# A change to a kernel

A Trainium2 kernel in Tile. Each change is traced through the code before it is run; then its result is given, and at the end why.

## The inputs

The reference program's inputs, by name, type and shape:

~~~text
L0_attn_hidden_states: float32 [4, 256, 512]
L0_attn_Wq: float32 [4096, 512]
L0_attn_bq: float32 [4096]
L0_attn_Wk: float32 [1024, 512]
L0_attn_bk: float32 [1024]
L0_attn_Wv: float32 [1024, 512]
L0_attn_bv: float32 [1024]
L0_attn_Wo: float32 [512, 4096]
L0_attn_M: float32 [8, 128, 128]
L0_attn_z: float32 [8, 128]
L0_ffn_W_base: float32 [512, 512]
L0_ffn_b_base: float32 [512]
L0_ffn_W_router: float32 [8, 512]
L0_ffn_A: float32 [8, 16, 512]
L0_ffn_B: float32 [8, 512, 16]
L1_attn_in_proj_w: float32 [18560, 512]
L1_attn_conv_w: float32 [10240, 1, 4]
L1_attn_conv_b: float32 [10240]
L1_attn_dt_bias: float32 [128]
L1_attn_A_log: float32 [128]
L1_attn_D: float32 [128]
L1_attn_norm_w: float32 [8192]
L1_attn_out_proj_w: float32 [512, 8192]
L1_ffn_W_up: float32 [512, 512]
L1_ffn_gate_w: float32 [4, 512]
L1_ffn_expert_bias: float32 [4]
L1_ffn_lora_A: float32 [4, 8, 512]
L1_ffn_lora_B: float32 [4, 512, 8]
~~~

## The kernel

This version passes the check below.

~~~python
from contextlib import ExitStack
import concourse.bass as bass
import concourse.tile as tile
from concourse import mybir
from concourse.masks import make_identity, make_lower_triangular, make_upper_triangular
from concourse._compat import with_exitstack
F32 = mybir.dt.float32
AF = mybir.ActivationFunctionType
ALU = mybir.AluOpType
AX = mybir.AxisListType
P = 128
NTOK = 1024
DM = 512
KT = DM // P
NT = NTOK // P
NKV = 8
NG = 4
NB = 4
SEQ = 256
NPAIR = 64
NGRP = 8
PPG = NPAIR // NGRP
INTER = 8192
TAPS = 4
PER_OUT = 4
T_GATE, T_X, T_B, T_C, T_DT = 0, 64, 128, 136, 144
@with_exitstack
def model_kernel(ctx: ExitStack, tc: tile.TileContext, a: dict, out: bass.AP):
    nc = tc.nc
    const = ctx.enter_context(tc.tile_pool(name="const", bufs=1))
    small = ctx.enter_context(tc.tile_pool(name="small", bufs=3))
    winp = ctx.enter_context(tc.tile_pool(name="winp", bufs=2))
    woutp = ctx.enter_context(tc.tile_pool(name="woutp", bufs=2))
    dram = ctx.enter_context(tc.tile_pool(name="dram", bufs=1, space=bass.MemoryType.DRAM))
    x = []
    acc = const.tile([P, NT, DM], F32, tag="acc", name="acc")
    x_d = dram.tile([NTOK, DM], F32, tag="x_d", name="x_d")
    xnT = const.tile([P, KT, NTOK], F32, tag="xnT", name="xnT")
    ident = const.tile([P, P], F32, tag="ident", name="ident")
    make_identity(nc, ident)
    tri_le = const.tile([P, P], F32, tag="tri_le", name="tri_le")
    make_upper_triangular(nc, tri_le)
    tri_gt = const.tile([P, P], F32, tag="tri_gt", name="tri_gt")
    make_lower_triangular(nc, tri_gt, diag=False)
    ones = const.tile([P, 1], F32, tag="ones", name="ones")
    nc.vector.memset(ones, 1.0)
    eps = const.tile([P, 1], F32, tag="eps", name="eps")
    nc.vector.memset(eps, 1e-5)
    rank = const.tile([P, 8], F32, tag="rank", name="rank")
    for e in range(8):
        nc.vector.memset(rank[:, e : e + 1], float(8 - e))
    def toks(t):
        return slice(t * P, (t + 1) * P)
    def flat(ps):
        return ps.rearrange("p a b -> p (a b)")
    def chunks(ap):
        return ap.rearrange("p (b c l) -> p b c l", c=2, l=P)
    def mm_features(ps, w, nfeat=KT):
        for n in range(2):
            for k in range(nfeat):
                nc.tensor.matmul(
                    ps[:, n, :],
                    lhsT=w[:, k, :],
                    rhs=xnT[:, k, n * 512 : (n + 1) * 512],
                    start=(k == 0),
                    stop=(k == nfeat - 1),
                )
    def layernorm(t, psum, xnp):
        st = small.tile([P, 6], F32, tag="ln_st", name=f"ln_st{t}")
        nc.vector.bn_stats(st, x[t])
        mv = small.tile([P, 2], F32, tag="ln_mv", name=f"ln_mv{t}")
        nc.vector.bn_aggr(mv, st)
        sd = small.tile([P, 1], F32, tag="ln_sd", name=f"ln_sd{t}")
        nc.scalar.activation(sd, mv[:, 1:2], AF.Sqrt, bias=eps, scale=1.0)
        rs = small.tile([P, 1], F32, tag="ln_rs", name=f"ln_rs{t}")
        nc.vector.reciprocal(rs, sd)
        xn = xnp.tile([P, DM], F32, tag="xn", name=f"xn{t}")
        nc.vector.tensor_scalar(xn, x[t], mv[:, 0:1], rs, ALU.subtract, ALU.mult)
        ps = psum.tile([P, 512], F32, tag="mm1", name=f"ln_ps{t}")
        for k in range(KT):
            nc.tensor.transpose(ps[:, toks(k)], xn[:, toks(k)], ident)
        nc.scalar.copy(xnT[:, :, toks(t)], ps.rearrange("p (k t) -> p k t", k=KT))
    def bcast(ap, shape):
        return ap.unsqueeze(len(shape) - 1).to_broadcast(shape)
    def bcast_mid(ap, shape):
        return ap.unsqueeze(1).to_broadcast(shape)
    def first_max(pool, v, E, name):
        sh = [P, NT, E]
        mx = pool.tile([P, NT], F32, tag="fm_mx", name=f"{name}_mx")
        nc.vector.tensor_reduce(mx, v, AX.X, ALU.max)
        sc = pool.tile(sh, F32, tag="fm_sc", name=f"{name}_sc")
        nc.vector.tensor_tensor(sc, v, bcast(mx, sh), ALU.is_equal)
        nc.vector.tensor_tensor(sc, sc, bcast_mid(rank[:, :E], sh), ALU.mult)
        ms = pool.tile([P, NT], F32, tag="fm_ms", name=f"{name}_ms")
        nc.vector.tensor_reduce(ms, sc, AX.X, ALU.max)
        oh = pool.tile(sh, F32, tag="fm_oh", name=f"{name}_oh")
        nc.vector.tensor_tensor(oh, sc, bcast(ms, sh), ALU.is_equal)
        return mx, oh
    def lora_mixture(name, E, R, w_base, w_cat, w_up, route, psum, pool, done):
        ER = E * R
        lg = pool.tile([P, NT, E], F32, tag="lg", name=f"{name}_lg")
        h = pool.tile([P, NT, P], F32, tag="e", name=f"{name}_h")
        if ER < P:
            nc.gpsimd.memset(h, 0.0)
        for t in range(NT):
            ps = psum.tile([P, 512], F32, tag="mm1", name=f"{name}_psl{t}")
            for k in range(KT):
                nc.tensor.matmul(
                    ps[:, : E + ER],
                    lhsT=xnT[:, k, toks(t)],
                    rhs=w_cat[:, k, :],
                    start=(k == 0),
                    stop=(k == KT - 1),
                )
            nc.vector.tensor_copy(lg[:, t, :], ps[:, :E])
            nc.vector.tensor_copy(h[:, t, :ER], ps[:, E : E + ER])
        hT = pool.tile([P, NTOK], F32, tag="sig", name=f"{name}_hT")
        def base(t):
            ps = psum.tile([P, 512], F32, tag="mm1", name=f"{name}_pso{t}")
            for k in range(KT):
                nc.tensor.matmul(
                    ps, lhsT=xnT[:, k, toks(t)], rhs=w_base[:, k, :], start=(k == 0), stop=False
                )
            return ps
        ahead = 3
        held = {t: base(t) for t in range(ahead)}
        cmb = route(lg)
        hv = h[:, :, :ER].rearrange("p t (e r) -> p t e r", r=R)
        nc.vector.tensor_tensor(hv, hv, cmb.unsqueeze(3).to_broadcast([P, NT, E, R]), ALU.mult)
        ps = psum.tile([P, 2, 512], F32, tag="mm2", name=f"{name}_psT")
        for t in range(NT):
            nc.tensor.transpose(flat(ps)[:, toks(t)], h[:, t, :], ident)
        nc.scalar.copy(hT, flat(ps))
        for t in range(NT):
            nc.tensor.matmul(held[t], lhsT=hT[:, toks(t)], rhs=w_up, start=False, stop=True)
            if t + ahead < NT:
                held[t + ahead] = base(t + ahead)
            nc.vector.tensor_tensor(x[t], held.pop(t), x[t], ALU.add)
            done(t)
    with ExitStack() as c0:
        cw = c0.enter_context(tc.tile_pool(name="w0", bufs=1))
        wqp = c0.enter_context(tc.tile_pool(name="wq0", bufs=3))
        stg = c0.enter_context(tc.tile_pool(name="stg0", bufs=2))
        act = c0.enter_context(tc.tile_pool(name="act0", bufs=2))
        xp = c0.enter_context(tc.tile_pool(name="x0", bufs=1))
        psum = c0.enter_context(tc.tile_pool(name="ps0", bufs=2, space=bass.MemoryType.PSUM))
        psum1 = c0.enter_context(tc.tile_pool(name="ps01", bufs=4, space=bass.MemoryType.PSUM))
        class Both:
            @staticmethod
            def tile(shape, dt, tag, name):
                return (psum if tag == "mm2" else psum1).tile(shape, dt, tag=tag, name=name)
        for t in range(NT):
            x.append(xp.tile([P, DM], F32, tag=f"x{t}", name=f"x{t}"))
            nc.sync.dma_start(out=x[t], in_=a["x"][toks(t), :])
        def load_wq(h):
            w = wqp.tile([P, KT, P], F32, tag="wq", name=f"wq{h}")
            nc.sync.dma_start(out=w, in_=a["wq"][h])
            return w
        wq = {h: load_wq(h) for h in range(3)}
        bq = cw.tile([P, NKV], F32, tag="bq", name="bq")
        nc.sync.dma_start(out=bq, in_=a["bq"])
        zz = cw.tile([P, NKV], F32, tag="z", name="z")
        nc.sync.dma_start(out=zz, in_=a["z"])
        mem = cw.tile([P, NKV, P], F32, tag="mem", name="mem")
        nc.sync.dma_start(out=mem, in_=a["M"])
        wo = cw.tile([P, NKV, DM], F32, tag="wo", name="wo")
        for h in range(NKV):
            s = stg.tile([P, NG, DM], F32, tag="wo_s", name=f"wo_s{h}")
            nc.gpsimd.dma_start(out=s, in_=a["wo"][h])
            nc.gpsimd.tensor_tensor(wo[:, h, :], s[:, 0, :], s[:, 1, :], ALU.add)
            nc.gpsimd.tensor_tensor(wo[:, h, :], wo[:, h, :], s[:, 2, :], ALU.add)
            nc.gpsimd.tensor_tensor(wo[:, h, :], wo[:, h, :], s[:, 3, :], ALU.add)
        f0_base = cw.tile([P, KT, DM], F32, tag="f0_base", name="f0_base")
        f0_cat = cw.tile([P, KT, 136], F32, tag="f0_cat", name="f0_cat")
        f0_up = cw.tile([P, DM], F32, tag="f0_up", name="f0_up")
        f0_bias = cw.tile([P, DM], F32, tag="f0_bias", name="f0_bias")
        nc.gpsimd.dma_start(out=f0_cat, in_=a["f0_cat"])
        nc.gpsimd.dma_start(out=f0_base, in_=a["f0_base"])
        nc.gpsimd.dma_start(out=f0_up, in_=a["f0_up"])
        nc.gpsimd.dma_start(out=f0_bias, in_=a["f0_bias"].to_broadcast([P, DM]))
        for t in range(NT):
            layernorm(t, Both, act)
        ret = [cw.tile([P, NTOK], F32, tag=f"ret{h}", name=f"ret{h}") for h in range(NKV)]
        sig, rtok = {}, {}
        def queries(h):
            w = wq.pop(h)
            ps = Both.tile([P, 2, 512], F32, "mm2", f"ps_q{h}")
            mm_features(ps, w)
            if h + 3 < NKV:
                wq[h + 3] = load_wq(h + 3)
            e = act.tile([P, NTOK], F32, tag="e", name=f"e{h}")
            nc.vector.tensor_scalar(e, flat(ps), bq[:, h : h + 1], 0.0, ALU.add, ALU.min)
            s = act.tile([P, NTOK], F32, tag="sig", name=f"sig{h}")
            nc.scalar.activation(s, flat(ps), AF.Relu, bias=bq[:, h : h + 1], scale=1.0)
            nc.scalar.activation(e, e, AF.Exp)
            nc.vector.tensor_tensor(s, s, e, ALU.add)
            sig[h] = s
        def retrieve(h):
            s = sig.pop(h)
            pn = Both.tile([P, 2, 512], F32, "mm2", f"ps_n{h}")
            pd = Both.tile([P, 512], F32, "mm1", f"ps_d{h}")
            for t in range(NT):
                nc.tensor.matmul(
                    pd[:, t : t + 1], lhsT=s[:, toks(t)], rhs=zz[:, h : h + 1], start=True, stop=True
                )
                nc.tensor.matmul(
                    flat(pn)[:, toks(t)], lhsT=s[:, toks(t)], rhs=mem[:, h, :], start=True, stop=True
                )
            rd = small.tile([P, NT], F32, tag="rd", name=f"rd{h}")
            nc.vector.tensor_scalar(rd, pd[:, :NT], 1e-6, None, ALU.add)
            nc.vector.reciprocal(rd, rd)
            r = act.tile([P, NT, P], F32, tag="rtok", name=f"rtok{h}")
            nc.vector.tensor_tensor(
                r, flat(pn).rearrange("p (t e) -> p t e", e=P), bcast(rd, [P, NT, P]), ALU.mult
            )
            rtok[h] = r
        def turn(h):
            r = rtok.pop(h)
            for half in range(2):
                ps = Both.tile([P, 512], F32, "mm1", f"ps_t{h}_{half}")
                for i in range(4):
                    nc.tensor.transpose(ps[:, toks(i)], r[:, half * 4 + i, :], ident)
                nc.scalar.copy(ret[h][:, half * 512 : (half + 1) * 512], ps)
        for i in range(NKV + 2):
            if i < NKV:
                queries(i)
            if 1 <= i <= NKV:
                retrieve(i - 1)
            if i >= 2:
                turn(i - 2)
        for t in range(NT):
            ps = Both.tile([P, 512], F32, "mm1", f"ps_o{t}")
            for h in range(NKV):
                nc.tensor.matmul(
                    ps, lhsT=ret[h][:, toks(t)], rhs=wo[:, h, :], start=(h == 0), stop=(h == NKV - 1)
                )
            nc.vector.tensor_tensor(x[t], ps, x[t], ALU.add)
            if t >= 1:
                layernorm(t - 1, Both, act)
        layernorm(NT - 1, Both, act)
        for t in range(NT):
            nc.gpsimd.tensor_tensor(x[t], x[t], f0_bias, ALU.add)
        def route_top2(lg):
            E = 8
            sh = [P, NT, E]
            mx = act.tile([P, NT], F32, tag="r_mx", name="r_mx")
            nc.vector.tensor_reduce(mx, lg, AX.X, ALU.max)
            p = act.tile(sh, F32, tag="r_p", name="r_p")
            nc.vector.tensor_tensor(p, lg, bcast(mx, sh), ALU.subtract)
            nc.scalar.activation(p, p, AF.Exp)
            sm = act.tile([P, NT], F32, tag="r_sm", name="r_sm")
            nc.vector.tensor_reduce(sm, p, AX.X, ALU.add)
            nc.vector.reciprocal(sm, sm)
            nc.vector.tensor_tensor(p, p, bcast(sm, sh), ALU.mult)
            p1, oh1 = first_max(act, p, E, "top1")
            rest = act.tile(sh, F32, tag="r_rest", name="r_rest")
            nc.vector.scalar_tensor_tensor(rest, oh1, -2.0, p, ALU.mult, ALU.add)
            p2, oh2 = first_max(act, rest, E, "top2")
            tot = act.tile([P, NT], F32, tag="r_tot", name="r_tot")
            nc.vector.tensor_tensor(tot, p1, p2, ALU.add)
            nc.vector.reciprocal(tot, tot)
            nc.vector.tensor_scalar(tot, tot, 2.0, None, ALU.mult)
            cmb = act.tile(sh, F32, tag="r_cmb", name="r_cmb")
            nc.vector.tensor_tensor(cmb, oh1, oh2, ALU.add)
            nc.vector.tensor_tensor(cmb, cmb, p, ALU.mult)
            nc.vector.tensor_tensor(cmb, cmb, bcast(tot, sh), ALU.mult)
            return cmb
        def then_norm(t):
            nc.sync.dma_start(out=x_d[toks(t), :], in_=x[t])
            if t >= 1:
                layernorm(t - 1, Both, act)
        lora_mixture("f0", 8, 16, f0_base, f0_cat, f0_up, route_top2, Both, act, then_norm)
        layernorm(NT - 1, Both, act)
    with ExitStack() as c1:
        cw = c1.enter_context(tc.tile_pool(name="w1", bufs=1))
        psum2 = c1.enter_context(tc.tile_pool(name="ps1", bufs=1, space=bass.MemoryType.PSUM))
        psum1 = c1.enter_context(tc.tile_pool(name="ps11", bufs=2, space=bass.MemoryType.PSUM))
        psumi = c1.enter_context(tc.tile_pool(name="ps1i", bufs=4, space=bass.MemoryType.PSUM))
        class Psum:
            @staticmethod
            def tile(shape, dt, tag, name):
                return {"mm2": psum2, "mm1": psum1, "in": psumi}[tag].tile(shape, dt, tag=tag, name=name)
        wdt = cw.tile([P, KT, P], F32, tag="wdt", name="wdt")
        nc.sync.dma_start(out=wdt, in_=a["win"][T_DT])
        convw = cw.tile([P, 80, TAPS], F32, tag="convw", name="convw")
        nc.sync.dma_start(out=convw, in_=a["convw"])
        convb = cw.tile([P, 80], F32, tag="convb", name="convb")
        nc.sync.dma_start(out=convb, in_=a["convb"])
        normw = cw.tile([P, NPAIR], F32, tag="normw", name="normw")
        nc.sync.dma_start(out=normw, in_=a["normw"])
        dd = cw.tile([P, NPAIR], F32, tag="dd", name="dd")
        nc.sync.dma_start(out=dd, in_=a["D"])
        ssq = cw.tile([P, NTOK], F32, tag="ssq", name="ssq")
        nc.gpsimd.memset(ssq, 0.0)
        dt = cw.tile([P, NT, P], F32, tag="dt", name="dt")
        cs = cw.tile([P, NT, P], F32, tag="cs", name="cs")
        dec = cw.tile([P, NB, P], F32, tag="dec", name="dec")
        cs_d = dram.tile([P, NTOK], F32, tag="cs_d", name="cs_d")
        ecs_d = dram.tile([P, NB * P], F32, tag="ecs_d", name="ecs_d")
        bcp = c1.enter_context(tc.tile_pool(name="bcp", bufs=1))
        b2 = c1.enter_context(tc.tile_pool(name="b2", bufs=2))
        wsp = c1.enter_context(tc.tile_pool(name="wsp", bufs=2))
        snp = c1.enter_context(tc.tile_pool(name="snp", bufs=1))
        b3 = c1.enter_context(tc.tile_pool(name="b3", bufs=3))
        xyp = c1.enter_context(tc.tile_pool(name="xyp", bufs=8))
        def time_steps():
            dtb = cw.tile([P, P], F32, tag="dtb", name="dtb")
            nc.sync.dma_start(out=dtb, in_=a["dt_bias"].to_broadcast([P, P]))
            na = cw.tile([P, P], F32, tag="na", name="na")
            nc.sync.dma_start(out=na, in_=a["A_log"].to_broadcast([P, P]))
            nc.scalar.activation(na, na, AF.Exp)
            ps = Psum.tile([P, 2, 512], F32, "mm2", "ps_dt")
            for t in range(NT):
                for k in range(KT):
                    nc.tensor.matmul(
                        flat(ps)[:, toks(t)],
                        lhsT=xnT[:, k, toks(t)],
                        rhs=wdt[:, k, :],
                        start=(k == 0),
                        stop=(k == KT - 1),
                    )
            sh = [P, NT, P]
            uv = b2.tile([P, 2, NT, P], F32, tag="cst", name="dt_uv")
            v, u = uv[:, 0], uv[:, 1]
            nc.vector.tensor_tensor(
                v, flat(ps).rearrange("p (t h) -> p t h", h=P), bcast_mid(dtb, sh), ALU.add
            )
            nc.scalar.activation(u, v, AF.Abs)
            nc.scalar.activation(u, u, AF.Exp, scale=-1.0)
            rs = b2.tile([P, 2, NT, P], F32, tag="cst", name="dt_rs")
            r, s2 = rs[:, 0], rs[:, 1]
            nc.vector.tensor_scalar(r, u, 2.0, None, ALU.add)
            nc.vector.reciprocal(r, r)
            nc.vector.tensor_tensor(u, u, r, ALU.mult)
            nc.vector.tensor_tensor(s2, u, u, ALU.mult)
            nc.vector.tensor_scalar(r, s2, 1.0 / 15, None, ALU.mult)
            for n in (13, 11, 9, 7, 5, 3):
                nc.vector.scalar_tensor_tensor(r, r, 1.0 / n, s2, ALU.add, ALU.mult)
            nc.vector.scalar_tensor_tensor(r, r, 1.0, u, ALU.add, ALU.mult)
            nc.vector.tensor_scalar(v, v, 0.0, None, ALU.max)
            nc.vector.scalar_tensor_tensor(dt, r, 2.0, v, ALU.mult, ALU.add)
            adt = b2.tile(sh, F32, tag="xdt", name="adt")
            nc.vector.tensor_scalar(na, na, -1.0, None, ALU.mult)
            nc.vector.tensor_tensor(adt, dt, bcast_mid(na, sh), ALU.mult)
            return adt
        def sums(adt):
            ps = Psum.tile([P, 2, 512], F32, "mm2", "ps_cs")
            for n in range(2):
                nc.tensor.matmul(
                    ps[:, n, :],
                    lhsT=tri_le,
                    rhs=adt[:, n * 4 : n * 4 + 4, :],
                    start=True,
                    stop=True,
                )
            nc.scalar.copy(cs, flat(ps).rearrange("p (t h) -> p t h", h=P))
            pr = Psum.tile([P, 512], F32, "mm1", "ps_rev")
            nc.tensor.matmul(
                pr,
                lhsT=tri_gt,
                rhs=adt.rearrange("p (b c) h -> p b c h", c=2)[:, :, 0, :],
                start=True,
                stop=True,
            )
            nc.scalar.activation(dec, pr.rearrange("p (b h) -> p b h", h=P), AF.Exp)
            ps = Psum.tile([P, 2, 512], F32, "mm2", "ps_csT")
            for t in range(NT):
                nc.tensor.transpose(flat(ps)[:, toks(t)], cs[:, t, :], ident)
            csT = b2.tile([P, NTOK], F32, tag="xdt", name="csT")
            nc.scalar.copy(csT, flat(ps))
            ecsT = b2.tile([P, NB, P], F32, tag="xdd", name="ecsT")
            nc.scalar.activation(ecsT, chunks(csT)[:, :, 1, :], AF.Exp)
            nc.sync.dma_start(out=cs_d, in_=csT)
            nc.sync.dma_start(out=ecs_d, in_=ecsT.rearrange("p b l -> p (b l)"))
        def quarter(k, n):
            return xnT[:, 2 * k : 2 * k + 2, n * 512 : (n + 1) * 512]
        tok = [bcp.tile([P, 2, 512], F32, tag=f"tok{i}", name=f"tok{i}") for i in range(4)]
        def token_sums():
            sub = lambda o, p, q: nc.vector.tensor_tensor(o, p, q, ALU.subtract)
            sub(tok[0], quarter(0, 1), quarter(0, 0))
            sub(tok[1], quarter(1, 1), tok[0])
            sub(tok[2], quarter(1, 1), quarter(0, 1))
            sub(tok[3], quarter(1, 0), tok[1])
        def weight_sums(n):
            w = weights[n]
            v = wsp.tile([P, 4, 2, P], F32, tag="wsum", name=f"wsum{n}")
            op = nc.gpsimd.tensor_tensor
            op(v[:, 0], w[:, 1, 0:2], w[:, 1, 2:4], ALU.add)
            op(v[:, 1], v[:, 0], w[:, 0, 0:2], ALU.subtract)
            op(v[:, 2], w[:, 0, 0:2], w[:, 1, 0:2], ALU.subtract)
            op(v[:, 3], w[:, 0, 2:4], v[:, 1], ALU.subtract)
            wsums[n] = v
        def project(n, one, two):
            w, v = weights.pop(n), wsums.pop(n)
            def product(ps, wt, tk, start=False):
                for k in range(2):
                    nc.tensor.matmul(
                        ps,
                        lhsT=wt[:, k, :],
                        rhs=tk[:, k, :],
                        start=start and k == 0,
                        stop=k == 1,
                        skip_group_check=not start,
                    )
            def keep(ps, i):
                c = snp.tile([P, 512], F32, tag=f"keep{i}", name=f"keep{n}_{i}")
                nc.scalar.copy(c, ps)
                return c
            pa = Psum.tile([P, 512], F32, "in", f"pa{n}")
            product(pa, w[:, 0, 0:2], quarter(0, 0), True)
            c1 = keep(pa, 0)
            pb = Psum.tile([P, 512], F32, "in", f"pb{n}")
            product(pb, w[:, 0, 2:4], quarter(1, 0), True)
            nc.vector.tensor_tensor(one[:, 0:512], pb, c1, ALU.add)
            pd = Psum.tile([P, 512], F32, "in", f"pd{n}")
            product(pd, v[:, 0], tok[0], True)
            product(pa, v[:, 1], tok[1])
            c2 = keep(pa, 1)
            yield
            product(pa, v[:, 2], tok[2])
            c3 = keep(pa, 2)
            nc.vector.tensor_tensor(two[:, 512:], pd, c3, ALU.add)
            yield
            product(pa, w[:, 1, 2:4], tok[3])
            product(pd, v[:, 3], quarter(1, 1))
            nc.vector.tensor_tensor(one[:, 512:], pd, c2, ALU.add)
            return pa
        def conv_silu(raw, i, dst):
            src = raw.rearrange("p (b t) -> p b t", t=SEQ)
            d = dst.rearrange("p (b t) -> p b t", t=SEQ)
            nc.scalar.activation(
                d, src, AF.Identity, bias=convb[:, i : i + 1], scale=convw[:, i, TAPS - 1 : TAPS]
            )
            for k in range(1, TAPS):
                nc.vector.scalar_tensor_tensor(
                    d[:, :, k:],
                    src[:, :, : SEQ - k],
                    convw[:, i, TAPS - 1 - k : TAPS - k],
                    d[:, :, k:],
                    ALU.mult,
                    ALU.add,
                )
            nc.scalar.activation(dst, dst, AF.Silu)
        def load_win(i0, i1, name):
            w = winp.tile([P, 2, KT, P], F32, tag="win", name=name)
            nc.sync.dma_start(out=w[:, 0], in_=a["win"][i0])
            nc.sync.dma_start(out=w[:, 1], in_=a["win"][i1])
            return w
        units = []
        for g in range(NGRP):
            units.append(("bc", g))
            units += [("pair", g * PPG + i) for i in range(PPG)]
        weights, wsums, held = {}, {}, {}
        group = {}
        def prefetch(n):
            if n < len(units):
                kind, i = units[n]
                t0, t1 = (T_B + i, T_C + i) if kind == "bc" else (T_X + i, T_GATE + i)
                weights[n] = load_win(t0, t1, f"win{n}")
                weight_sums(n)
        def stage_a(n):
            kind, i = units[n]
            raw = bcp.tile([P, NTOK], F32, tag="raw", name=f"raw{n}")
            first = xyp.tile([P, NTOK], F32, tag="xy", name=f"xT{n}")
            second = b3.tile([P, NTOK], F32, tag="sg", name=f"sg{n}")
            if kind == "bc":
                raw2 = xyp.tile([P, NTOK], F32, tag="xy", name=f"raw2_{n}")
                pa = yield from project(n, raw, raw2)
                nc.scalar.copy(raw2[:, :512], pa)
                conv_silu(raw, 64 + i, first)
                conv_silu(raw2, 72 + i, second)
                held[n] = [first, second]
            else:
                pa = yield from project(n, raw, second)
                conv_silu(raw, i, first)
                nc.scalar.activation(second[:, :512], pa, AF.Silu)
                nc.scalar.activation(second[:, 512:], second[:, 512:], AF.Silu)
                held[n] = {"xT": first, "sg": second}
            prefetch(n + 2)
            yield
        def load_sums(n):
            kind, j = units[n]
            if kind == "bc":
                return
            cst = b2.tile([P, 2, NT, P], F32, tag="cst", name=f"cst{j}")
            nc.sync.dma_start(
                out=cst.rearrange("p h c l -> p (h c l)"),
                in_=cs_d[2 * j : 2 * j + 2, :]
                .rearrange("h t -> (h t)")
                .unsqueeze(0)
                .to_broadcast([P, 2 * NTOK]),
            )
            ecs = b2.tile([P, NB * P], F32, tag="ecs", name=f"ecs{j}")
            for hh in range(2):
                nc.sync.dma_start(
                    out=ecs[hh * 64 : (hh + 1) * 64, :],
                    in_=ecs_d[2 * j + hh : 2 * j + hh + 1, :].to_broadcast([64, NB * P]),
                )
            held[n].update(cst=cst, ecs=ecs)
        def stage_t(n):
            kind, i = units[n]
            if kind == "bc":
                bt, ct = held.pop(n)
                ps = Psum.tile([P, 2, 512], F32, "mm2", f"ps_g0{i}")
                p1 = Psum.tile([P, 512], F32, "mm1", f"ps_g1{i}")
                for b in range(NB):
                    nc.tensor.matmul(
                        flat(ps)[:, b * SEQ : (b + 1) * SEQ],
                        lhsT=bt[:, toks(2 * b)],
                        rhs=ct[:, b * SEQ : (b + 1) * SEQ],
                        start=True,
                        stop=True,
                    )
                    nc.tensor.matmul(
                        p1[:, toks(b)],
                        lhsT=bt[:, toks(2 * b + 1)],
                        rhs=ct[:, toks(2 * b + 1)],
                        start=True,
                        stop=True,
                    )
                gt = bcp.tile([P, NT, P], F32, tag="gt", name=f"gt{i}")
                gv = gt.rearrange("p (b c) l -> p b c l", c=2)
                nc.vector.tensor_tensor(
                    gv[:, :, 0, :],
                    chunks(flat(ps))[:, :, 0, :],
                    bcast_mid(tri_le, [P, NB, P]),
                    ALU.mult,
                )
                nc.vector.tensor_tensor(
                    gv[:, :, 1, :],
                    p1.rearrange("p (b l) -> p b l", l=P),
                    bcast_mid(tri_le, [P, NB, P]),
                    ALU.mult,
                )
                g01 = b2.tile([P, NB, P], F32, tag="g01", name=f"g01{i}")
                nc.scalar.copy(g01, chunks(flat(ps))[:, :, 1, :])
                group[i] = {"gt": gt, "g01": g01}
                return
            j, hd, gr = i, held[n], group[i // PPG]
            ps = Psum.tile([P, 2, 512], F32, "mm2", f"ps_xt{j}")
            for t in range(NT):
                nc.tensor.transpose(flat(ps)[:, toks(t)], hd["xT"][:, toks(t)], ident)
            xdt = b2.tile([P, NT, P], F32, tag="xdt", name=f"xdt{j}")
            sh = [P, NT, 2, 64]
            nc.vector.tensor_tensor(
                xdt.rearrange("p c (h e) -> p c h e", e=64),
                flat(ps).rearrange("p (c h e) -> p c h e", h=2, e=64),
                bcast(dt[:, :, 2 * j : 2 * j + 2], sh),
                ALU.mult,
            )
            xdd = b2.tile([P, NB, P], F32, tag="xdd", name=f"xdd{j}")
            for hh in range(2):
                e = slice(hh * 64, (hh + 1) * 64)
                nc.gpsimd.tensor_tensor(
                    xdd[:, :, e],
                    xdt.rearrange("p (b c) f -> p b c f", c=2)[:, :, 0, e],
                    bcast(dec[:, :, 2 * j + hh], [P, NB, 64]),
                    ALU.mult,
                )
            m = hd["cst"]
            for hh in range(2):
                for c in range(NT):
                    nc.vector.tensor_scalar(
                        m[:, hh, c, :],
                        m[:, hh, c, :],
                        cs[:, c, 2 * j + hh : 2 * j + hh + 1],
                        0.0,
                        ALU.subtract,
                        ALU.min,
                    )
            nc.scalar.activation(
                m.rearrange("p h c l -> p (h c l)"), m.rearrange("p h c l -> p (h c l)"), AF.Exp
            )
            mv = m.rearrange("p h c l -> p h (c l)")
            nc.vector.tensor_tensor(
                mv,
                mv,
                bcast_mid(gr["gt"].rearrange("p c l -> p (c l)"), [P, 2, NTOK]),
                ALU.mult,
            )
            hd["xdt"], hd["xdd"] = xdt, xdd
        ys = []
        def stage_c(n):
            kind, j = units[n]
            if kind == "bc":
                return
            hd, gr = held.pop(n), group[j // PPG]
            xdt, xdd, m = hd["xdt"], hd["xdd"], hd["cst"]
            py = Psum.tile([P, 2, 512], F32, "mm2", f"ps_y{j}")
            for c in range(NT):
                for hh in range(2):
                    e = slice(hh * 64, (hh + 1) * 64)
                    nc.tensor.matmul(
                        flat(py)[e, toks(c)], lhsT=xdt[:, c, e], rhs=m[:, hh, c, :], start=True, stop=True
                    )
            po = Psum.tile([P, 512], F32, "mm1", f"ps_yo{j}")
            for b in range(NB):
                nc.tensor.matmul(
                    po[:, toks(b)], lhsT=xdd[:, b, :], rhs=gr["g01"][:, b, :], start=True, stop=True
                )
            y = hd["xT"]
            nc.vector.scalar_tensor_tensor(y, y, dd[:, j : j + 1], flat(py), ALU.mult, ALU.add)
            yo = b2.tile([P, NB, P], F32, tag="yo", name=f"yo{j}")
            nc.vector.tensor_tensor(
                yo,
                po.rearrange("p (b l) -> p b l", l=P),
                hd["ecs"].rearrange("p (b l) -> p b l", l=P),
                ALU.mult,
            )
            y1 = chunks(y)[:, :, 1, :]
            nc.gpsimd.tensor_tensor(y1, y1, yo, ALU.add)
            sq = bcp.tile([P, NTOK], F32, tag="sq", name=f"sq{j}")
            nc.scalar.activation(sq, y, AF.Square)
            nc.gpsimd.tensor_tensor(ssq, ssq, sq, ALU.add)
            nc.vector.scalar_tensor_tensor(
                y, y, normw[:, j : j + 1], hd["sg"], ALU.mult, ALU.mult
            )
            ys.append(y)
        wouts = {}
        def load_wout(q):
            if q < NPAIR // PER_OUT:
                w = woutp.tile([P, PER_OUT, DM], F32, tag="wout", name=f"wout{q}")
                nc.sync.dma_start(out=w, in_=a["wout"][q])
                wouts[q] = w
        def out_project(q):
            mine = [ys.pop(0) for _ in range(PER_OUT)]
            w = wouts.pop(q)
            for t in range(NT):
                ps = Psum.tile([P, 512], F32, "mm1", f"ps_p{q}_{t}")
                for i in range(PER_OUT):
                    nc.tensor.matmul(
                        ps,
                        lhsT=mine[i][:, toks(t)],
                        rhs=w[:, i, :],
                        start=(i == 0),
                        stop=(i == PER_OUT - 1),
                    )
                if q == 0:
                    nc.vector.tensor_copy(acc[:, t, :], ps)
                else:
                    nc.vector.tensor_tensor(acc[:, t, :], ps, acc[:, t, :], ALU.add)
            load_wout(q + 2)
        token_sums()
        prefetch(0)
        prefetch(1)
        adt = time_steps()
        load_wout(0)
        load_wout(1)
        nproj = 0
        for n in range(len(units) + 3):
            a_steps = stage_a(n) if n < len(units) else iter(())
            next(a_steps, None)
            if 0 <= n - 1 < len(units):
                stage_t(n - 1)
            next(a_steps, None)
            if len(ys) >= PER_OUT:
                out_project(nproj)
                nproj += 1
            if 0 <= n - 2 < len(units):
                stage_c(n - 2)
            next(a_steps, None)
            if n == 1:
                sums(adt)
            if n < len(units):
                load_sums(n)
        pv = Psum.tile([P, 512], F32, "mm1", "ps_var")
        for t in range(NT):
            nc.tensor.matmul(pv[:, t : t + 1], lhsT=ssq[:, toks(t)], rhs=ones, start=True, stop=True)
        rs = small.tile([P, NT], F32, tag="rms", name="rms")
        nc.scalar.activation(rs, pv[:, :NT], AF.Sqrt, bias=eps, scale=1.0 / INTER)
        nc.vector.reciprocal(rs, rs)
        x_v = x_d.rearrange("(t p) d -> p t d", p=P)
        for q in range(2):
            xr = b2.tile([P, 4, DM], F32, tag="cst", name=f"xr{q}")
            nc.sync.dma_start(out=xr, in_=x_v[:, 4 * q : 4 * q + 4, :])
            for i in range(4):
                t = 4 * q + i
                x[t] = acc[:, t, :]
                nc.vector.scalar_tensor_tensor(
                    x[t], x[t], rs[:, t : t + 1], xr[:, i, :], ALU.mult, ALU.add
                )
    with ExitStack() as c2:
        cw = c2.enter_context(tc.tile_pool(name="w2", bufs=1))
        act = c2.enter_context(tc.tile_pool(name="act2", bufs=2))
        psum2 = c2.enter_context(tc.tile_pool(name="ps2", bufs=2, space=bass.MemoryType.PSUM))
        psum1 = c2.enter_context(tc.tile_pool(name="ps21", bufs=4, space=bass.MemoryType.PSUM))
        class Psum2:
            @staticmethod
            def tile(shape, dt, tag, name):
                return (psum2 if tag == "mm2" else psum1).tile(shape, dt, tag=tag, name=name)
        f1_cat = cw.tile([P, KT, 36], F32, tag="f1_cat", name="f1_cat")
        nc.sync.dma_start(out=f1_cat, in_=a["f1_cat"])
        f1_base = cw.tile([P, KT, DM], F32, tag="f1_base", name="f1_base")
        nc.sync.dma_start(out=f1_base, in_=a["f1_base"])
        f1_up = cw.tile([P, DM], F32, tag="f1_up", name="f1_up")
        nc.gpsimd.memset(f1_up, 0.0)
        nc.sync.dma_start(out=f1_up[:32, :], in_=a["f1_up"])
        f1_bias = cw.tile([P, 4], F32, tag="f1_bias", name="f1_bias")
        nc.sync.dma_start(out=f1_bias, in_=a["f1_bias"].to_broadcast([P, 4]))
        for t in range(NT):
            layernorm(t, Psum2, act)
        def route_top1(lg):
            nc.vector.tensor_tensor(lg, lg, bcast_mid(f1_bias, [P, NT, 4]), ALU.add)
            return first_max(act, lg, 4, "f1")[1]
        def store(t):
            nc.sync.dma_start(out=out[toks(t), :], in_=x[t])
        lora_mixture("f1", 4, 8, f1_base, f1_cat, f1_up, route_top1, Psum2, act, store)
def kernel(**inputs):
    import numpy as np
    import concourse.bacc as bacc
    from concourse.bass_utils import run_bass_kernel_spmd
    i = {n: np.asarray(v) for n, v in inputs.items()}
    def stationary(w, n):
        return w.reshape(n, P, KT, P).transpose(0, 3, 2, 1)
    def moving(w):
        return w.T.reshape(KT, P, w.shape[0]).transpose(1, 0, 2)
    def columns(v):
        return v.reshape(-1, P).T
    a, f, s, g = "L0_attn_", "L0_ffn_", "L1_attn_", "L1_ffn_"
    laid = {
        "x": i[a + "hidden_states"].reshape(NTOK, DM),
        "wq": stationary(i[a + "Wq"].reshape(NKV, NG, P, DM)[:, 0].reshape(NKV * P, DM), NKV),
        "bq": i[a + "bq"].reshape(NKV, NG, P)[:, 0].T,
        "wo": i[a + "Wo"].T.reshape(NKV, NG, P, DM).transpose(0, 2, 1, 3),
        "M": i[a + "M"].transpose(1, 0, 2),
        "z": i[a + "z"].T,
        "f0_base": moving(i[f + "W_base"]),
        "f0_bias": i[f + "b_base"].reshape(1, DM),
        "f0_cat": moving(np.concatenate([i[f + "W_router"], i[f + "A"].reshape(P, DM)])),
        "f0_up": i[f + "B"].transpose(0, 2, 1).reshape(P, DM),
        "win": stationary(i[s + "in_proj_w"], 145),
        "convw": i[s + "conv_w"].reshape(80, P, TAPS).transpose(1, 0, 2),
        "convb": columns(i[s + "conv_b"]),
        "dt_bias": i[s + "dt_bias"].reshape(1, P),
        "A_log": i[s + "A_log"].reshape(1, P),
        "D": columns(np.repeat(i[s + "D"], 64)),
        "normw": columns(i[s + "norm_w"]),
        "wout": i[s + "out_proj_w"].T.reshape(NPAIR // PER_OUT, PER_OUT, P, DM).transpose(0, 2, 1, 3),
        "f1_base": moving(i[g + "W_up"]),
        "f1_cat": moving(np.concatenate([i[g + "gate_w"], i[g + "lora_A"].reshape(32, DM)])),
        "f1_bias": i[g + "expert_bias"].reshape(1, 4),
        "f1_up": i[g + "lora_B"].transpose(0, 2, 1).reshape(32, DM),
    }
    nc = bacc.Bacc("TRN2", target_bir_lowering=False, num_devices=1)
    arrays, args = {}, {}
    for name, v in laid.items():
        v = np.ascontiguousarray(v)
        arrays[f"in_{name}"] = v
        args[name] = nc.dram_tensor(f"in_{name}", v.shape, mybir.dt.from_np(v.dtype), kind="ExternalInput").ap()
    out = nc.dram_tensor("out", (NTOK, DM), F32, kind="ExternalOutput").ap()
    with tile.TileContext(nc) as tc:
        model_kernel(tc, args, out)
    r = run_bass_kernel_spmd(nc, [arrays], core_ids=[0])
    return r.results[0]["out"].reshape(NB, SEQ, DM)
~~~

## The check

Each version is built for the chip and then run in the instruction-level simulator with its race detector on. The run must end, and the outputs must be finite and agree with the reference within bounds. A version can fail by a data race, a semaphore race, a deadlock, NaN or inf, wrong values, a read of memory that it has not written, or a refusal by the build. The simulator fills memory that was never written with NaN and refuses most reads of bytes that still belong to an earlier tile. Tile gives a tile its slot at its first write; tiles of one tag take their slots in the order in which the code first writes them, while other ready work may be reordered; a deadlock over slots is found when the kernel is built. The race detector takes semaphore waits and drains, with what follows from them, as order. Queue order serves between TensorE's matmuls and transposes, except in the row-tile case below; on another engine it does not order a compute instruction's write after an earlier compute instruction's read, whatever the distance. It also counts as data races, when nothing orders them, two engines on one PSUM bank and 32-partition quadrant, reads included; two matmuls from different row tiles of one tiling mode into one bank and quadrant; and two Pool instructions in which different Q7 cores both read or both write the same 16 partitions, the cores being counted from each operand's start partition. A wait on an engine's compute instruction covers its earlier compute instructions. Most reads of SBUF or PSUM bytes last written under another tensor's name are refused, padding included.

## Change 1, to the kernel above

~~~diff
--- before.py
+++ after.py
@@ -30,7 +30,7 @@
     const = ctx.enter_context(tc.tile_pool(name="const", bufs=1))
     small = ctx.enter_context(tc.tile_pool(name="small", bufs=3))
     winp = ctx.enter_context(tc.tile_pool(name="winp", bufs=2))
-    woutp = ctx.enter_context(tc.tile_pool(name="woutp", bufs=2))
+    woutp = ctx.enter_context(tc.tile_pool(name="woutp", bufs=6))
     dram = ctx.enter_context(tc.tile_pool(name="dram", bufs=1, space=bass.MemoryType.DRAM))
     x = []
     acc = const.tile([P, NT, DM], F32, tag="acc", name="acc")
@@ -294,9 +294,8 @@
         nc.gpsimd.memset(ssq, 0.0)
         dt = cw.tile([P, NT, P], F32, tag="dt", name="dt")
         cs = cw.tile([P, NT, P], F32, tag="cs", name="cs")
-        dec = cw.tile([P, NB, P], F32, tag="dec", name="dec")
+        rev = cw.tile([P, NB, P], F32, tag="rev", name="rev")
         cs_d = dram.tile([P, NTOK], F32, tag="cs_d", name="cs_d")
-        ecs_d = dram.tile([P, NB * P], F32, tag="ecs_d", name="ecs_d")
         bcp = c1.enter_context(tc.tile_pool(name="bcp", bufs=1))
         b2 = c1.enter_context(tc.tile_pool(name="b2", bufs=2))
         wsp = c1.enter_context(tc.tile_pool(name="wsp", bufs=2))
@@ -362,19 +361,17 @@
                 start=True,
                 stop=True,
             )
-            nc.scalar.activation(dec, pr.rearrange("p (b h) -> p b h", h=P), AF.Exp)
+            nc.scalar.copy(rev, pr.rearrange("p (b h) -> p b h", h=P))
             ps = Psum.tile([P, 2, 512], F32, "mm2", "ps_csT")
             for t in range(NT):
                 nc.tensor.transpose(flat(ps)[:, toks(t)], cs[:, t, :], ident)
             csT = b2.tile([P, NTOK], F32, tag="xdt", name="csT")
             nc.scalar.copy(csT, flat(ps))
-            ecsT = b2.tile([P, NB, P], F32, tag="xdd", name="ecsT")
-            nc.scalar.activation(ecsT, chunks(csT)[:, :, 1, :], AF.Exp)
             nc.sync.dma_start(out=cs_d, in_=csT)
-            nc.sync.dma_start(out=ecs_d, in_=ecsT.rearrange("p b l -> p (b l)"))
         def quarter(k, n):
             return xnT[:, 2 * k : 2 * k + 2, n * 512 : (n + 1) * 512]
-        tok = [bcp.tile([P, 2, 512], F32, tag=f"tok{i}", name=f"tok{i}") for i in range(4)]
+        tok = [bcp.tile([P, 2, 512], F32, tag=f"tok{i}", name=f"tok{i}") for i in range(3)]
+        tok.insert(2, quarter(0, 1))
         def token_sums():
             sub = lambda o, p, q: nc.vector.tensor_tensor(o, p, q, ALU.subtract)
             sub(tok[0], quarter(0, 1), quarter(0, 0))
@@ -406,24 +403,25 @@
                 c = snp.tile([P, 512], F32, tag=f"keep{i}", name=f"keep{n}_{i}")
                 nc.scalar.copy(c, ps)
                 return c
+            pd = Psum.tile([P, 512], F32, "in", f"pd{n}")
+            product(pd, v[:, 0], tok[0], True)
+            c3 = keep(pd, 0)
             pa = Psum.tile([P, 512], F32, "in", f"pa{n}")
             product(pa, w[:, 0, 0:2], quarter(0, 0), True)
-            c1 = keep(pa, 0)
+            c1 = keep(pa, 1)
+            yield
             pb = Psum.tile([P, 512], F32, "in", f"pb{n}")
             product(pb, w[:, 0, 2:4], quarter(1, 0), True)
             nc.vector.tensor_tensor(one[:, 0:512], pb, c1, ALU.add)
-            pd = Psum.tile([P, 512], F32, "in", f"pd{n}")
-            product(pd, v[:, 0], tok[0], True)
             product(pa, v[:, 1], tok[1])
-            c2 = keep(pa, 1)
+            c2 = keep(pa, 2)
+            product(pd, v[:, 3], quarter(1, 1))
+            nc.vector.tensor_tensor(one[:, 512:], pd, c2, ALU.add)
             yield
             product(pa, v[:, 2], tok[2])
-            c3 = keep(pa, 2)
-            nc.vector.tensor_tensor(two[:, 512:], pd, c3, ALU.add)
+            nc.vector.tensor_tensor(two[:, 512:], pa, c3, ALU.add)
             yield
             product(pa, w[:, 1, 2:4], tok[3])
-            product(pd, v[:, 3], quarter(1, 1))
-            nc.vector.tensor_tensor(one[:, 512:], pd, c2, ALU.add)
             return pa
         def conv_silu(raw, i, dst):
             src = raw.rearrange("p (b t) -> p b t", t=SEQ)
@@ -460,7 +458,7 @@
                 weight_sums(n)
         def stage_a(n):
             kind, i = units[n]
-            raw = bcp.tile([P, NTOK], F32, tag="raw", name=f"raw{n}")
+            raw = b2.tile([P, NTOK], F32, tag="raw", name=f"raw{n}")
             first = xyp.tile([P, NTOK], F32, tag="xy", name=f"xT{n}")
             second = b3.tile([P, NTOK], F32, tag="sg", name=f"sg{n}")
             if kind == "bc":
@@ -490,13 +488,7 @@
                 .unsqueeze(0)
                 .to_broadcast([P, 2 * NTOK]),
             )
-            ecs = b2.tile([P, NB * P], F32, tag="ecs", name=f"ecs{j}")
-            for hh in range(2):
-                nc.sync.dma_start(
-                    out=ecs[hh * 64 : (hh + 1) * 64, :],
-                    in_=ecs_d[2 * j + hh : 2 * j + hh + 1, :].to_broadcast([64, NB * P]),
-                )
-            held[n].update(cst=cst, ecs=ecs)
+            held[n].update(cst=cst)
         def stage_t(n):
             kind, i = units[n]
             if kind == "bc":
@@ -548,67 +540,46 @@
                 bcast(dt[:, :, 2 * j : 2 * j + 2], sh),
                 ALU.mult,
             )
-            xdd = b2.tile([P, NB, P], F32, tag="xdd", name=f"xdd{j}")
+            m = hd["cst"]
+            m01 = b2.tile([P, 2, NB, P], F32, tag="m01", name=f"m01_{j}")
             for hh in range(2):
-                e = slice(hh * 64, (hh + 1) * 64)
-                nc.gpsimd.tensor_tensor(
-                    xdd[:, :, e],
-                    xdt.rearrange("p (b c) f -> p b c f", c=2)[:, :, 0, e],
-                    bcast(dec[:, :, 2 * j + hh], [P, NB, 64]),
-                    ALU.mult,
-                )
-            m = hd["cst"]
-            for hh in range(2):
+                h = 2 * j + hh
+                for b in range(NB):
+                    nc.scalar.activation(
+                        m01[:, hh, b, :], m[:, hh, 2 * b + 1, :], AF.Exp, bias=rev[:, b, h : h + 1]
+                    )
                 for c in range(NT):
-                    nc.vector.tensor_scalar(
-                        m[:, hh, c, :],
-                        m[:, hh, c, :],
-                        cs[:, c, 2 * j + hh : 2 * j + hh + 1],
-                        0.0,
-                        ALU.subtract,
-                        ALU.min,
+                    nc.scalar.activation(
+                        m[:, hh, c, :], m[:, hh, c, :], AF.Relu, bias=cs[:, c, h : h + 1], scale=-1.0
                     )
             nc.scalar.activation(
-                m.rearrange("p h c l -> p (h c l)"), m.rearrange("p h c l -> p (h c l)"), AF.Exp
+                m.rearrange("p h c l -> p (h c l)"), m.rearrange("p h c l -> p (h c l)"), AF.Exp, scale=-1.0
             )
-            mv = m.rearrange("p h c l -> p h (c l)")
-            nc.vector.tensor_tensor(
-                mv,
-                mv,
-                bcast_mid(gr["gt"].rearrange("p c l -> p (c l)"), [P, 2, NTOK]),
-                ALU.mult,
-            )
-            hd["xdt"], hd["xdd"] = xdt, xdd
+            for e, cb in ((m, gr["gt"]), (m01, gr["g01"])):
+                ev = e.rearrange("p h c l -> p h (c l)")
+                nc.vector.tensor_tensor(
+                    ev, ev, bcast_mid(cb.rearrange("p c l -> p (c l)"), ev.shape), ALU.mult
+                )
+            hd["xdt"], hd["m01"] = xdt, m01
         ys = []
         def stage_c(n):
             kind, j = units[n]
             if kind == "bc":
                 return
-            hd, gr = held.pop(n), group[j // PPG]
-            xdt, xdd, m = hd["xdt"], hd["xdd"], hd["cst"]
+            hd = held.pop(n)
+            xdt, m, m01 = hd["xdt"], hd["cst"], hd["m01"]
             py = Psum.tile([P, 2, 512], F32, "mm2", f"ps_y{j}")
             for c in range(NT):
                 for hh in range(2):
                     e = slice(hh * 64, (hh + 1) * 64)
-                    nc.tensor.matmul(
-                        flat(py)[e, toks(c)], lhsT=xdt[:, c, e], rhs=m[:, hh, c, :], start=True, stop=True
-                    )
-            po = Psum.tile([P, 512], F32, "mm1", f"ps_yo{j}")
-            for b in range(NB):
-                nc.tensor.matmul(
-                    po[:, toks(b)], lhsT=xdd[:, b, :], rhs=gr["g01"][:, b, :], start=True, stop=True
-                )
+                    o = flat(py)[e, toks(c)]
+                    nc.tensor.matmul(o, lhsT=xdt[:, c, e], rhs=m[:, hh, c, :], start=True, stop=c % 2 == 0)
+                    if c % 2:
+                        nc.tensor.matmul(
+                            o, lhsT=xdt[:, c - 1, e], rhs=m01[:, hh, c // 2, :], start=False, stop=True
+                        )
             y = hd["xT"]
             nc.vector.scalar_tensor_tensor(y, y, dd[:, j : j + 1], flat(py), ALU.mult, ALU.add)
-            yo = b2.tile([P, NB, P], F32, tag="yo", name=f"yo{j}")
-            nc.vector.tensor_tensor(
-                yo,
-                po.rearrange("p (b l) -> p b l", l=P),
-                hd["ecs"].rearrange("p (b l) -> p b l", l=P),
-                ALU.mult,
-            )
-            y1 = chunks(y)[:, :, 1, :]
-            nc.gpsimd.tensor_tensor(y1, y1, yo, ALU.add)
             sq = bcp.tile([P, NTOK], F32, tag="sq", name=f"sq{j}")
             nc.scalar.activation(sq, y, AF.Square)
             nc.gpsimd.tensor_tensor(ssq, ssq, sq, ALU.add)
@@ -617,52 +588,60 @@
             )
             ys.append(y)
         wouts = {}
-        def load_wout(q):
-            if q < NPAIR // PER_OUT:
-                w = woutp.tile([P, PER_OUT, DM], F32, tag="wout", name=f"wout{q}")
-                nc.sync.dma_start(out=w, in_=a["wout"][q])
-                wouts[q] = w
-        def out_project(q):
-            mine = [ys.pop(0) for _ in range(PER_OUT)]
-            w = wouts.pop(q)
-            for t in range(NT):
-                ps = Psum.tile([P, 512], F32, "mm1", f"ps_p{q}_{t}")
-                for i in range(PER_OUT):
-                    nc.tensor.matmul(
-                        ps,
-                        lhsT=mine[i][:, toks(t)],
-                        rhs=w[:, i, :],
-                        start=(i == 0),
-                        stop=(i == PER_OUT - 1),
-                    )
-                if q == 0:
-                    nc.vector.tensor_copy(acc[:, t, :], ps)
-                else:
-                    nc.vector.tensor_tensor(acc[:, t, :], ps, acc[:, t, :], ALU.add)
-            load_wout(q + 2)
-        token_sums()
+        def load_wout(j):
+            if j < NPAIR:
+                w = woutp.tile([P, DM], F32, tag="wout", name=f"wout{j}")
+                nc.sync.dma_start(out=w, in_=a["wout"][j])
+                wouts[j] = w
+        behind = [0] * PER_OUT
+        def out_project(q, t, upto):
+            j0 = behind[q]
+            ps = Psum.tile([P, 512], F32, "mm1", f"ps_p{upto}_{t}")
+            for j in range(j0, upto):
+                nc.tensor.matmul(
+                    ps,
+                    lhsT=ys[j][:, toks(t)],
+                    rhs=wouts[j],
+                    start=(j == j0),
+                    stop=(j == upto - 1),
+                )
+            if j0 == 0:
+                nc.vector.tensor_copy(acc[:, t, :], ps)
+            else:
+                nc.vector.tensor_tensor(acc[:, t, :], ps, acc[:, t, :], ALU.add)
         prefetch(0)
         prefetch(1)
         adt = time_steps()
-        load_wout(0)
-        load_wout(1)
-        nproj = 0
+        token_sums()
+        for j in range(6):
+            load_wout(j)
+        added = 0
         for n in range(len(units) + 3):
             a_steps = stage_a(n) if n < len(units) else iter(())
+            upto, q = len(ys), (len(ys) - 1) % PER_OUT
+            fresh = upto > added
+            next(a_steps, None)
+            if fresh:
+                out_project(q, 2 * q, upto)
+            next(a_steps, None)
+            if 0 <= n - 2 < len(units):
+                stage_c(n - 2)
+            next(a_steps, None)
+            if fresh:
+                out_project(q, 2 * q + 1, upto)
+                behind[q] = added = upto
+                load_wout(min(behind) + 5) if upto >= PER_OUT else None
             next(a_steps, None)
             if 0 <= n - 1 < len(units):
                 stage_t(n - 1)
-            next(a_steps, None)
-            if len(ys) >= PER_OUT:
-                out_project(nproj)
-                nproj += 1
-            if 0 <= n - 2 < len(units):
-                stage_c(n - 2)
-            next(a_steps, None)
             if n == 1:
                 sums(adt)
             if n < len(units):
                 load_sums(n)
+        for q in range(PER_OUT):
+            if behind[q] < NPAIR:
+                for t in (2 * q, 2 * q + 1):
+                    out_project(q, t, NPAIR)
         pv = Psum.tile([P, 512], F32, "mm1", "ps_var")
         for t in range(NT):
             nc.tensor.matmul(pv[:, t : t + 1], lhsT=ssq[:, toks(t)], rhs=ones, start=True, stop=True)
@@ -735,7 +714,7 @@
         "A_log": i[s + "A_log"].reshape(1, P),
         "D": columns(np.repeat(i[s + "D"], 64)),
         "normw": columns(i[s + "norm_w"]),
-        "wout": i[s + "out_proj_w"].T.reshape(NPAIR // PER_OUT, PER_OUT, P, DM).transpose(0, 2, 1, 3),
+        "wout": i[s + "out_proj_w"].T.reshape(NPAIR, P, DM),
         "f1_base": moving(i[g + "W_up"]),
         "f1_cat": moving(np.concatenate([i[g + "gate_w"], i[g + "lora_A"].reshape(32, DM)])),
         "f1_bias": i[g + "expert_bias"].reshape(1, 4),
~~~

### Trace

**Step 1. Hunks in order.**
- `woutp` goes from 2 to 6 buffers; the tile later becomes `[P, DM]`.
- `dec` becomes `rev`; `ecs_d` goes.
- `sums` copies the reverse sums without Exp; `ecsT` and its DMA go.
- `tok` has three tiles plus `quarter(0, 1)` of `xnT` at index 2.
- `project` is reordered and has three yields (was two); `two[:, 512:]` now takes `pa` and `c3`.
- `raw` moves to `b2`, two slots.
- `ecs` goes. `stage_t` gains `m01` and Relu/Exp on ScalarE, and loses `xdd`.
- `stage_c` adds a second matmul into `py`; `po` and `yo` go.
- `out_project` works on two token tiles per q, with `behind`; the main loop is reordered.
- The host layout of `wout` becomes `[64, P, DM]`.

**Step 2. Space.** Per partition, `wout` is 6×2 KiB against 2×8 KiB: −4. One `tok` tile goes: −4. `raw` goes from 4 to 8: +4. `xdd`, `ecs` and `yo` at two slots of 2 KiB each: −12. `m01` adds 2×4 = +8. `rev` replaces `dec`. The sum is −8 KiB. PSUM stays 2+2+4 = 8 banks.

**Step 3. Does the in-place `tok[2]` destroy a value still needed?** After the insert, `tok` is [t0, t1, quarter(0,1), t2]. `sub(tok[0], quarter(0, 1), quarter(0, 0))` reads the quarter first. `sub(tok[2], quarter(1, 1), quarter(0, 1))` overwrites it element for element, its output being exactly its second input. `tok[3]` reads `quarter(1, 0)` and `tok[1]`. `time_steps` reads all of `xnT`, and `token_sums()` now stands after `adt = time_steps()`, so Tile orders the write after those matmuls. `project` names quarters (0,0), (1,0) and (1,1) only. The next reader of `xnT` is the last phase, after `layernorm` rewrites it. The move of the call is what closes this.

**Step 4. Algebra of `project`.** Write A11, A12 for `w[:, 0]`, A21, A22 for `w[:, 1]`, and Bkn for the original quarters. `pd` = (A21+A22)(B12−B11), kept as `c3`. `pa` = A11·B11, kept as `c1`; `pb` = A12·B21; their sum is the first half of `one`. `pa` += v1·tok1 gives U2, kept as `c2`. `pd` += v3·B22, and `pd + c2` is C12. `pa` += v2·tok2 gives U3, and `pa + c3` is C22. `pa` += A22·tok3 is C21. All four match the old results. In `pa` and `pd` only the first matmul has start; each tile fills its own bank, so no other group clears its bits. ScalarE's reads in between touch no bits, and Tile orders them.

**Step 5. Generator steps.** There are three yields in `project` and one in `stage_a`, and the loop makes four `next` calls. `held[n]` is set in the fourth, before `load_sums(n)`. `stage_t(n-1)` finds `cst` from the previous trip. `stage_c(n-2)` finds `xdt` and `m01` from the trip before. At n=0, `len(ys)` is 0, `q` is 3 and `fresh` is false.

**Step 6. Slots of `keep`, `in`, `sg`, `raw`.** `c3` dies in the third step and the next unit writes `keep0` in its first. `in` takes three tiles a unit from four slots; `pa` ends in the fourth step on reads that need nothing of the next unit. `sg` of a pair unit n is first written in step 2's successor, the third call, and that of a bc unit in the fourth, both after `stage_c(n-2)`; three slots cover that even when `stage_c` is a bc no-op. `raw` dies in its own trip.

**Step 7. Can `xy` run out?** `ys[j]` is read at upto = j+1 to j+4. In steady state at the fourth call six tiles live: four in `ys`, one awaiting `stage_c`, and the new one. At a bc unit with next pair j0, `raw2` is first written in the third call: pairs j0−6 to j0−1 are live, making 7. Pair j0−6 waits only for the second `out_project` of that trip, which does not depend on `raw2`. Next trip: j0−4 to j0−1, `bt`, new: 6. On the trip without a fresh y (n = 9g+3): j0−3 to j0+1 and the new one, 6. Eight slots are enough.

**Step 8. `wout` slots and indices.** Loads 0 to 5 are up front. At upto=4, `behind` = [1,2,3,4], min+5 = 6, and tile 0 has had its last read. At upto=u the load is u+2, into the slot of u−4, whose last reader is this same trip. At u=61 it is 63; later ones fail `j < NPAIR`. `wouts[u-1]` was loaded at u−3. No load is skipped or repeated, since `fresh` requires `upto > added`.

**Step 9. Sum coverage.** q=0 takes j 0, then 1..4, 5..8, up to 57..60; q=1 takes 0..1, then 2..5. `upto` is captured before `stage_c` appends, so both halves use one range. `j0 == 0` holds once for each q, so `acc` is written before it is added to. At n=73 `ys` reaches 64; at n=74 q=3 takes 60..63, leaving `behind` = [61,62,63,64]. The tail covers q 0 to 2. Names `ps_p64_0` to `ps_p64_7` do not repeat. The host reshape gives `wout[j]` the 128 rows of pair j.

**Step 10. Decay values.** `Relu(-m + cs)` then `Exp(scale=-1.0)` is exp(min(cs_l − cs_s, 0)), as before. `m01` is exp(cs_l + rev_s) for l in the second chunk, equal to the old `dec` times `ecs`, with nonpositive arguments. Is `m` overwritten before `m01` reads it? For each `hh` the four `m01` activations precede the Relu loop, and that loop touches only its own `hh`; Tile tracks the write after read. `rev` and `cs` are written at n=1, and `stage_t` first reads them at n=2. Biases are `[P,1]`, legal on ScalarE.

**Step 11. Multiplies.** `ev` is [P,2,1024] or [P,2,512], against `gt` or `g01` flattened to 1024 or 512. `gt` has one slot: bc unit 9g writes it at trip 9g+1, after `stage_t(9g-1)` at trip 9g. `g01` is now read only in `stage_t`.

**Step 12. Accumulation in `py`.** On odd c, start=True on `o` is followed at once by start=False on the same `o`. The Trainium skill (PSUM) states that first_mm clears bits over the bank and written quadrants, not data; finished neighbours keep their values, and no other group is open. Both contract 128 rows, so there is one row tile. `xdt[:, c-1]` with `m01[:, hh, c//2]` pairs chunk 2b with its target. `xdt` and `m01` of the previous pair die in `stage_c`, before the next `stage_t`. `adt` and `csT` share tag `xdt`, and `adt` ends in `sums` at n=1.

**Step 13. Weighing.** No fault was found. The riskiest new access is the in-place write of `xnT`'s quarter (0,1), closed by `token_sums()` standing after `time_steps()` and by `project` never naming that quarter. The remaining risk is a builder detail such as `ev.shape` passed to `to_broadcast`. The forecast is a pass.

Verdict before the run: it passes the check (chance of passing: 88 in 100).

### Result

The version passed the check.

## Why change 1 passed

A near version produced NaN or inf:

~~~text
NonfiniteError: dt.float32@cst40_6940_set+1024:[[2048, 128], [1, 128]]_acted has 28 nonfinite elements, 0.1708984375%
~~~

From that version to this one:

~~~diff
--- before.py
+++ after.py
@@ -294,5 +294,5 @@
         nc.gpsimd.memset(ssq, 0.0)
         dt = cw.tile([P, NT, P], F32, tag="dt", name="dt")
-        ncs = cw.tile([P, NT, P], F32, tag="ncs", name="ncs")
+        cs = cw.tile([P, NT, P], F32, tag="cs", name="cs")
         rev = cw.tile([P, NB, P], F32, tag="rev", name="rev")
         cs_d = dram.tile([P, NTOK], F32, tag="cs_d", name="cs_d")
@@ -353,5 +353,5 @@
                     stop=True,
                 )
-            nc.scalar.mul(ncs, flat(ps).rearrange("p (t h) -> p t h", h=P), -1.0)
+            nc.scalar.copy(cs, flat(ps).rearrange("p (t h) -> p t h", h=P))
             pr = Psum.tile([P, 512], F32, "mm1", "ps_rev")
             nc.tensor.matmul(
@@ -365,7 +365,7 @@
             ps = Psum.tile([P, 2, 512], F32, "mm2", "ps_csT")
             for t in range(NT):
-                nc.tensor.transpose(flat(ps)[:, toks(t)], ncs[:, t, :], ident)
+                nc.tensor.transpose(flat(ps)[:, toks(t)], cs[:, t, :], ident)
             csT = b2.tile([P, NTOK], F32, tag="xdt", name="csT")
-            nc.scalar.mul(csT, flat(ps), -1.0)
+            nc.scalar.copy(csT, flat(ps))
             nc.sync.dma_start(out=cs_d, in_=csT)
         def quarter(k, n):
@@ -551,15 +551,13 @@
                 for c in range(NT):
                     nc.scalar.activation(
-                        m[:, hh, c, :], m[:, hh, c, :], AF.Exp, bias=ncs[:, c, h : h + 1]
+                        m[:, hh, c, :], m[:, hh, c, :], AF.Relu, bias=cs[:, c, h : h + 1], scale=-1.0
                     )
+            nc.scalar.activation(
+                m.rearrange("p h c l -> p (h c l)"), m.rearrange("p h c l -> p (h c l)"), AF.Exp, scale=-1.0
+            )
             for e, cb in ((m, gr["gt"]), (m01, gr["g01"])):
                 ev = e.rearrange("p h c l -> p h (c l)")
-                nc.vector.scalar_tensor_tensor(
-                    ev,
-                    ev,
-                    1.0,
-                    bcast_mid(cb.rearrange("p c l -> p (c l)"), ev.shape),
-                    ALU.min,
-                    ALU.mult,
+                nc.vector.tensor_tensor(
+                    ev, ev, bcast_mid(cb.rearrange("p c l -> p (c l)"), ev.shape), ALU.mult
                 )
             hd["xdt"], hd["m01"] = xdt, m01
~~~

The easiest place to break is the sign of the exponent. `m[:, hh, c, :]` is loaded with cs_l, and the exponent wanted is cs_l − cs_s. `cs` falls with time because `na` is negated, so every position with l before s is positive, and `tri_le` removes those only later, through `gt`.

The passing lines compute `AF.Relu` with `bias=cs[...]`, `scale=-1.0`, which gives max(cs_s − cs_l, 0). They then apply `AF.Exp` with `scale=-1.0`, so nothing exceeds 1. The `m01` Exp needs no clamp: both of its terms are sums of nonpositive steps.

The near version ran `AF.Exp, bias=ncs[...]` on the raw difference and clamped afterwards with `1.0 ... ALU.min`. The message names a `cst` tile, offset 1024, pattern `[[2048, 128], [1, 128]]`, written by an activation. That is hh=1, c=0 of a 2048-element row, and 28 of 16384 elements is 0.1709%. The check stops at that write, before the `min`. The deciding rule, no inf even on the way, comes from the check and the message. The message does not list the 28 elements, but at every unmasked position the exponent is at most 0, so only masked positions can overflow Exp. Whether the later `min` and mask would give right values on a chip is not run.

The trace in hindsight. The forecast was right. Step 10 decided it: it reduced the two activations to "exp(min(cs_l − cs_s, 0)), as before" and found the arguments of `m01` nonpositive. It did not say that the unclamped difference can overflow Exp, and step 13 ranked the in-place write of `xnT` as the riskiest access instead. Recounted and agreeing: −8 KiB, 8 banks, at most 7 of 8 `xy` slots, load u+2 into the slot of u−4, `behind` = [61,62,63,64]. The pass settles the open doubt on `ev.shape` passed to `to_broadcast`. No step rested on left-out lines.

To carry over. When a decay matrix is exponentiated before its causal mask, check that the clamp stands before Exp: a `min` or mask after it comes too late for a check that refuses inf on the way.
